# A change to a kernel

A Trainium2 kernel in raw Bass. Each change is traced through the code before it is run; then its result is given, and at the end why.

## The inputs

From the reference program:

~~~python
kernel_name = 'mk_prb_d4_jaxref_r8_d48a6e'
~~~

The reference program's inputs, by name, type and shape:

~~~text
L0_attn_x: float32 [4, 512, 128]
L0_attn_Wq: float32 [128, 128]
L0_attn_Wk: float32 [128, 128]
L0_attn_Wv: float32 [128, 128]
L0_attn_Wo: float32 [128, 128]
L0_attn_W_down_kv: float32 [128, 32]
L0_attn_W_up_k: float32 [32, 128]
L0_attn_W_up_v: float32 [32, 128]
L0_ffn_U1: float32 [128, 32]
L0_ffn_V1: float32 [32, 512]
L0_ffn_b1: float32 [512]
L0_ffn_U2: float32 [512, 32]
L0_ffn_V2: float32 [32, 128]
L0_ffn_b2: float32 [128]
L1_attn_u: float32 [128]
L1_attn_W: float32 [384, 128]
L1_attn_b: float32 [384]
L1_attn_gamma: float32 [128]
L1_attn_beta: float32 [128]
L1_ffn_w_gate: float32 [352, 128]
L1_ffn_w_up: float32 [352, 128]
L1_ffn_w_down: float32 [128, 352]
L2_attn_basis_q: float32 [32, 128]
L2_attn_phase_q: float32 [128, 32]
L2_attn_amp_q: float32 [128, 32]
L2_attn_basis_k: float32 [32, 128]
L2_attn_phase_k: float32 [128, 32]
L2_attn_amp_k: float32 [128, 32]
L2_attn_basis_v: float32 [32, 128]
L2_attn_phase_v: float32 [128, 32]
L2_attn_amp_v: float32 [128, 32]
L2_attn_basis_o: float32 [32, 128]
L2_attn_phase_o: float32 [128, 32]
L2_attn_amp_o: float32 [128, 32]
L2_ffn_router_w: float32 [128, 32]
L2_ffn_w_gate: float32 [32, 128, 96]
L2_ffn_w_up: float32 [32, 128, 96]
L2_ffn_w_down: float32 [32, 96, 128]
L2_ffn_sh_gate: float32 [128, 256]
L2_ffn_sh_up: float32 [128, 256]
L2_ffn_sh_down: float32 [256, 128]
L2_ffn_sh_gate_w: float32 [128, 1]
L3_attn_wq: float32 [128, 128]
L3_attn_bq: float32 [128]
L3_attn_wk: float32 [128, 128]
L3_attn_bk: float32 [128]
L3_attn_wv: float32 [128, 128]
L3_attn_bv: float32 [128]
L3_attn_wo: float32 [128, 128]
L3_attn_bo: float32 [128]
L3_attn_rot_cos: float32 [512, 4]
L3_attn_rot_sin: float32 [512, 4]
L3_ffn_Wg: float32 [128, 16]
L3_ffn_W1: float32 [16, 128, 256]
L3_ffn_b1: float32 [16, 256]
L3_ffn_W11: float32 [16, 128, 256]
L3_ffn_b11: float32 [16, 256]
L3_ffn_W2: float32 [16, 256, 128]
L3_ffn_b2: float32 [16, 128]
L3_ffn_Ws1: float32 [128, 512]
L3_ffn_bs1: float32 [512]
L3_ffn_Ws11: float32 [128, 512]
L3_ffn_bs11: float32 [512]
L3_ffn_Ws2: float32 [512, 128]
L3_ffn_bs2: float32 [128]
~~~

## The kernel

This version passes the check below. Parts that the changes do not touch are left out, as marked.

~~~python
import numpy as np
from contextlib import ExitStack
import concourse.bass as bass
from concourse import mybir
F32 = mybir.dt.float32
BF16 = mybir.dt.bfloat16
I32 = mybir.dt.int32
ALU = mybir.AluOpType
ACT = mybir.ActivationFunctionType
AX = mybir.AxisListType
NB, S, D = 4, 512, 128
NT = NB * S // 128
H, DH = 16, 8
C0 = 10000.0
MAGIC = 12582912.0
NEG = -3.0e38
CH2 = 26
CH3 = 36
class Queues:
    def __init__(self, nc, ctx):
        self.nc, self.ctx = nc, ctx
        self.names = ("pe", "dve", "act", "pool", "sp")
        self.sem = {n: ctx.enter_context(nc.semaphore("q_" + n)) for n in self.names}
        self.count = {n: 0 for n in self.names}
        self.todo = {n: [] for n in self.names}
        self.seen = {n: {} for n in self.names}
# ... lines 27 to 45 left out
    def _put(self, en, fn, deps, inc):
        waits = self._waits(en, deps)
        def go(e):
            for sem, val in waits:
                e.wait_ge(sem, val)
            ins = fn(e)
            if inc is not None:
                ins.then_inc(*inc)
        self.todo[en].append(go)
    def call(self, en, fn, *deps):
        self.wait_only(en, *deps)
        self.todo[en].append(fn)
    def last(self, en):
        return (en, self.sem[en], self.count[en]) if self.count[en] else None
    def op(self, en, fn, *deps):
        self.count[en] += 1
        self._put(en, fn, deps, (self.sem[en], 1))
        return (en, self.sem[en], self.count[en])
    def quiet(self, en, fn, *deps):
        self._put(en, fn, deps, None)
    def group(self, name):
        return [name, self.ctx.enter_context(self.nc.semaphore("d_" + name)), 0]
    def dma(self, en, grp, out, in_, *deps, **kw):
        grp[2] += 16
        self._put(en, lambda e: e.dma_start(out, in_, **kw), deps, (grp[1], 16))
        return (grp[0], grp[1], grp[2])
    def wait_only(self, en, *deps):
        waits = self._waits(en, deps)
        def go(e):
            for sem, val in waits:
                e.wait_ge(sem, val)
        self.todo[en].append(go)
    def run(self, block):
        @block.tensor
        def _(e):
            for f in self.todo["pe"]:
                f(e)
        @block.vector
        def _(e):
            for f in self.todo["dve"]:
                f(e)
        @block.scalar
        def _(e):
            for f in self.todo["act"]:
                f(e)
        @block.gpsimd
        def _(e):
            for f in self.todo["pool"]:
                f(e)
        @block.sync
        def _(e):
            for f in self.todo["sp"]:
                f(e)
def program(nc, T, out):
    with ExitStack() as ctx:
        build(nc, ctx, T, out)
def build(nc, ctx, T, out):
    q = Queues(nc, ctx)
    def sb(name, shape, dt=F32):
        return ctx.enter_context(nc.sbuf_tensor(name, shape, dt))
    def dve(fn, *deps, chain=True):
        return q.op("dve", fn, *deps, q.last("dve") if chain else None)
    def act(fn, *deps, chain=True):
        return q.op("act", fn, *deps, q.last("act") if chain else None)
    def pool(fn, *deps, chain=True):
        return q.op("pool", fn, *deps, q.last("pool") if chain else None)
    def pe(fn, *deps):
        return q.op("pe", fn, *deps)
    def peq(fn, *deps):
        q.quiet("pe", fn, *deps)
    def mm(o, l, r, st=True, sp=True):
        return lambda e: e.matmul(o, l, r, start=st, stop=sp)
    def copy(en, o, i, *deps, chain=True):
        if en == "act":
            return act(lambda e: e.copy(o, i), *deps, chain=chain)
        if en == "pool":
            return pool(lambda e: e.tensor_copy(o, i), *deps, chain=chain)
        return dve(lambda e: e.tensor_copy(o, i), *deps, chain=chain)
    def tt(o, a, b, op, *deps, chain=True):
        return dve(lambda e: e.tensor_tensor(o, a, b, op), *deps, chain=chain)
    def ts(o, a, s1, s2, op0, op1, *deps, chain=True):
        if op1 is None:
            return dve(lambda e: e.tensor_scalar(o, a, s1, None, op0), *deps, chain=chain)
        return dve(lambda e: e.tensor_scalar(o, a, s1, s2, op0, op1), *deps, chain=chain)
    def stt(o, a, s, b, op0, op1, *deps, chain=True):
        return dve(lambda e: e.scalar_tensor_tensor(out=o, in0=a, scalar=s, in1=b, op0=op0, op1=op1),
                   *deps, chain=chain)
    def actf(o, i, f, *deps, chain=True, **kw):
        return act(lambda e: e.activation(o, i, f, **kw), *deps, chain=chain)
    X = sb("X", [128, NT, D])
    XN = sb("XN", [128, NT, D])
    XT = sb("XT", [128, NB * S])
    YT = XN[:, :, :].rearrange("p n d -> p (n d)")
    RA = sb("RA", [128, 22528])
    RB = sb("RB", [128, 13824])
    PR = [RA[:, 12288 + 2048 * i:12288 + 2048 * i + 2048].rearrange("p (a k) -> p a k", a=4) for i in range(5)]
# ... lines 142 to 146 left out
    QK = sb("QK", [128, 2, 512])
# ... lines 148 to 153 left out
    R = sb("R", [128, 512])
# ... lines 155 to 162 left out
    rs = sb("rs", [128, NT])
    W4 = sb("W4", [128, 4, 128])
    W5 = sb("W5", [128, 3, 128])
    wsm = sb("wsm", [128, 512])
# ... lines 167 to 169 left out
    PS = ctx.enter_context(nc.psum_tensor("PS", [128, 8, 512], F32))
    bank = [PS[:, i, :] for i in range(8)]
    free = [[] for _ in range(8)]
# ... lines 173 to 202 left out
    Y = RB[:, 2048:4096].rearrange("p (u j k) -> p u j k", u=2, j=2)
# ... lines 204 to 210 left out
    d_ones = nc.dram_tensor("d_ones", (3, 4, 512), BF16, kind="Internal").ap()
    t_ones = q.dma("sp", q.group("ones"), d_ones.rearrange("c h t -> (c h t)").rearrange("(p k) -> p k", p=128), oneb[:, 0:48], t_on1)
    NT2, NT3 = 96, 48
    xd = [nc.dram_tensor(f"xd{i}", (n * 128, 128), F32, kind="Internal").ap() for i, n in enumerate((NT2, NT3))]
    yd = [nc.dram_tensor(f"yd{i}", (n * 128, 128), F32, kind="Internal").ap() for i, n in enumerate((NT2, NT3))]
# ... lines 216 to 222 left out
    def stats(src, deps):
        for n in range(NT):
            dve(lambda e, n=n: e.bn_stats(st[:, n, :], src[:, n, :]), deps, chain=False)
        t = q.last("dve")
        for n in range(NT):
            dve(lambda e, n=n: e.bn_aggr(mv[:, n, :], st[:, n, :]), t, chain=False)
        t = ts(sd[:, :], mv[:, :, 1], 1e-5, None, ALU.add, None)
        t = act(lambda e: e.sqrt(sd[:, :], sd[:, :]), t)
        return dve(lambda e: e.reciprocal(rs[:, :], sd[:, :]), t)
    def norm(src, dst, deps):
        t = stats(src, deps)
        toks = []
        for n in range(NT):
            toks.append(ts(dst[:, n, :], src[:, n, :], mv[:, n, 0:1], rs[:, n:n + 1], ALU.subtract, ALU.mult, t, chain=False))
        return toks
    def transpose4(bk, srcs, deps):
        for j, s in enumerate(srcs):
            fn = lambda e, j=j, s=s: e.transpose(bank[bk][0:s.shape[-1], j * 128:j * 128 + s.shape[0]], s, ident[0:s.shape[0], 0:s.shape[0]])
            if j == len(srcs) - 1:
                t = pe(fn, deps, free[bk], t_c)
            else:
                peq(fn, deps, free[bk], t_c)
        return t
    def to_features(src, dst, toks, more=None):
        res = []
        for i in range(4):
            bk = 4 + i
            t = transpose4(bk, [src[:, 4 * i + j, :] for j in range(4)], toks[4 * i:4 * i + 4])
            t = copy("act" if i % 2 else "dve", dst[:, 512 * i:512 * i + 512], bank[bk], t, more, chain=False)
            free[bk] = [t]
            res.append(t)
        return res
    xl = [[] for _ in range(NT)]
    def back_to_x(b, src, dep, bk):
        t = transpose4(bk, [src[:, 128 * j:128 * j + 128] for j in range(4)], [dep])
        xv = X[:, 4 * b:4 * b + 4, :].rearrange("p n d -> p (n d)")
        t2 = tt(xv, bank[bk], xv, ALU.add, t, xl[4 * b:4 * b + 4])
        free[bk] = [t2]
        for j in range(4):
            xl[4 * b + j] = [t2]
        return t, t2
    scr = [nc.dram_tensor(f"scr{i}", (128, 3, 2, 512), BF16, kind="Internal").ap() for i in range(8)]
    scr3 = [nc.dram_tensor(f"scr3{i}", (8, 3, 2, 16, 16, 32), BF16, kind="Internal").ap() for i in range(4)]
    def split_to_dram(layer, b, toks):
        g1 = q.group(f"s{layer * 4 + b}")
        en = pool if layer == 0 else dve
# ... lines 269 to 279 left out
    g_stk = [q.group(f"k{i}") for i in range(4)]
    def stack(layer, n, t_w, wait_buf):
        b, u = n // 4, n % 4
        g2 = g_stk[u]
        for c in range(9):
            for w in range(2):
# ... lines 286 to 288 left out
                else:
                    src = scr3[b][:, part, w, 4 * u:4 * u + 4, :, :].rearrange("d h g t -> d h (g t)")
                t_r = q.dma("sp", g2, stk[8 * c:8 * c + 8, u, w, :, :], src, t_w, wait_buf)
        if layer:
            t_r = q.dma("sp", g2, stk[72:75, u, 1, :, :], d_ones, t_ones, wait_buf)
        return t_r
    def spin(g):
        try:
            next(g)
            return True
        except StopIteration:
            return False
# ... lines 301 to 307 left out
        t2 = dve(lambda e: e.reciprocal(rl[:, :, :], v[:, :, :, 8]), t, st.get("rl"), chain=False)
# ... lines 309 to 312 left out
        free[7] = [t3]
# ... lines 314 to 322 left out
        free[7] = [t]
# ... lines 324 to 327 left out
    def turn():
        turns[0] = 6 - turns[0]
        return turns[0]
    def attention(layer, prep, finish, begin, rate=0.0, moe=None):
# ... lines 332 to 345 left out
        def unit(n):
            return (n // 4) % 4, n % 4
# ... lines 348 to 402 left out
        def exps0(n, u):
            pb, nb = n % 3, n % 4
            for j in range(2):
                qt = 2 * u + j
                t4 = actf(PR[pb][:, qt, :], Y[:, u, j, :], ACT.Exp, st[("y", u)], p_free[pb], chain=False, bias=nm[:, nb, qt:qt + 1])
            exp_t.setdefault(n, []).append(t4)
            y_free[u] = t4
            nm_free[(nb, u)] = t4
# ... lines 411 to 425 left out
        def stage0(n, k):
            for u in range(2):
                if n < total:
                    scores0(n, u)
                if 0 <= k < total:
                    turn0(k, u)
                if n < total:
                    exps0(n, u)
                for kt in (2 * u, 2 * u + 1):
                    value_matmuls(k, kt)
        def rowmax(n, qt):
            u, h = unit(n)
            g = n // 4
            bk = turn()
            t = pe(mm(bank[bk], stk[0:72, u, 0, h, 128 * qt:128 * qt + 128], stk[0:72, u, 1, h, :]), ready[n // 4], free[bk])
            c = 4 * (n % 4) + qt
            t = dve(lambda e: e.tensor_reduce(nmx[:, g % 3, c:c + 1], bank[bk], AX.X, ALU.max, negate=True),
                    t, nm_free.get(g % 3), chain=False)
            free[bk] = [t]
            st["nm"] = t
            if n % 4 == 3 and qt == 3:
                loading.append(maxima(g))
        def weights(n, kt):
            u, h = unit(n)
            bk = 1 + 4 * (kt % 2)
            t = pe(mm(bank[bk], stk[0:75, u, 1, h, 128 * kt:128 * kt + 128], stk[0:75, u, 0, h, :]), m_ready[n // 4], free[bk])
            t = actf(PR[n % 5][:, kt, :], bank[bk], ACT.Exp, t, slot_free[n % 5], chain=False)
            free[bk] = [t]
            evac_t.setdefault(n, []).append(t)
            st_free[n // 4] = q.last("pe")
        def stage2(n, k):
            for i in range(4):
                if n < total:
                    rowmax(n, i)
                if 0 <= k < total:
                    weights(k, i)
                value_matmuls(k, i)
                advance(rate)
        def advance(n):
            st["credit"] += n
            while st["credit"] >= 1.0:
                st["credit"] -= 1.0
                for m in moe:
                    spin(m)
        def load(b):
            old = st.get("tw")
            for x in prep(b, st):
                if st.get("tw") is not old:
                    written[b] = st["tw"]
                    while st["n"] < 16 * (b - 1) + lag:
                        yield
                yield
            written[b] = st["tw"]
            vready[b] = st["tv"]
        lag = 2 if layer == 0 else 8
        nslot = 6 if layer == 0 else 5
        slots = (lambda n: pt_slot[n % 6]) if layer == 0 else (lambda n: PR[n % 5])
        st["credit"] = 0.0
        st["n"] = 0
        for x in load(0):
            pass
        ready[0] = stack(lidx, 0, written[0], list(begin))
        yield
        for n in range(total + lag + 2):
            k = n - lag
            st["n"] = n
            if n < total:
                if n % 16 == 1 and n // 16 + 1 < 4:
                    loading.append(load(n // 16 + 1))
                u = n // 4 + 1
                if n % 4 == 0 and u < 16:
                    ready[u] = stack(lidx, u, written[u // 4], [st_free.get(u - 4), begin])
            (stage0 if layer == 0 else stage2)(n, k)
            for gs in (running, loading):
                for g in list(gs):
                    if not spin(g):
                        gs.remove(g)
        while running:
            for g in list(running):
                if not spin(g):
                    running.remove(g)
        for m in moe or ():
            while spin(m):
                pass
    tn = norm(X, XN, [t_x])
    xt = to_features(XN, XT, tn)
    t_wkv = tt(W4[:, 1, :], W4[:, 1, :], W4[:, 2, :], ALU.add, t_c)
    def bs(b):
        return slice(512 * b, 512 * b + 512)
# ... lines 515 to 518 left out
    for b in range(4):
        t = pe(mm(bank[0][0:32, :], U1, XT[:, bs(b)]), xt[b], t_w0, free[0])
        tp = copy("dve", R[0:32, :], bank[0][0:32, :], t, tprev)
        free[0] = [tp]
# ... lines 523 to 532 left out
        free[3] = [t]
        t2 = copy("dve", OT4[0:32, :], R[32:64, :], t, tprev)
# ... lines 535 to 537 left out
        free[0] = [t]
# ... lines 539 to 544 left out
        free[7] = [t1]
        yield
        t = pe(mm(bank[7], W4[:, 1, :], XT[:, bs(b)]), t_wkv, free[7])
        t2 = copy("act", R[:, :], bank[7], t, st.get("r"), tprev)
        free[7] = [t2]
# ... lines 550 to 552 left out
        t2 = copy("act", lat, bank[7][0:32, :], t, st.get("lat"))
        free[7] = [t2]
        yield
        t = pe(mm(bank[7], Wuk, lat), t2, free[7])
        t3 = copy("act", QK[:, 1, :], bank[7], t)
        free[7] = [t3]
# ... lines 559 to 565 left out
        free[7] = [tv]
# ... lines 567 to 569 left out
    def finish0(b, dep, state):
        t = pe(mm(bank[7], W4[:, 3, :], OTf[:, :]), dep, free[7])
        state["otf"] = t
        t = tt(fin[:, :], bank[7], YT[:, bs(b)], ALU.add, t, state.get("fin"))
        free[7] = [t]
        yield
        t, t2 = back_to_x(b, fin, t, 7)
        state["fin"] = t
        xdone.append(t2)
# ... lines 579 to 614 left out
    tn = norm(X, XN, [xdone])
    XM = RA[:, 16640:18688].rearrange("p (n d) -> p n d", n=16)
# ... lines 617 to 622 left out
        free[bk] = [t]
# ... lines 624 to 627 left out
    free[0] = [t_wt1]
# ... lines 629 to 632 left out
    SC = RA[:, 16400:16432].rearrange("p (u k) -> p u k", u=2)
# ... lines 634 to 688 left out
        free[0] = [t]
# ... lines 690 to 692 left out
    free[0] = [t_wq]
# ... lines 694 to 721 left out
        free[6] = [t]
        back_to_x(b, fin, t, 7)
    x1 = q.last("dve")
    pe1, act1, dve1 = q.last("pe"), q.last("act"), q.last("dve")
# ... lines 726 to 736 left out
    rw = wsm[:, 0:33]
# ... lines 738 to 747 left out
        t_w2a = q.dma("sp", g_w2a, am[:, 32 * i:32 * i + 32], T["L2_attn_amp_" + n])
    tn = norm(X, XN, [x1])
    xt = to_features(XN, XT, tn)
    TWO_PI = 2.0 * np.pi
# ... lines 752 to 770 left out
    t_wt2 = copy("dve", woT2[:, :], bank[0][0:32, 128:256], tp)
    tp = transpose4(1, [bas[0:96, 0, :], bas[0:32, 1, :]], [t_w2a])
    copy("dve", baT2[:, 0:96], bank[1][:, 0:96], tp)
    t_wt2 = copy("dve", baT2[:, 96:128], bank[1][:, 128:160], tp)
    free[0] = free[1] = [t_wt2]
    t_wt2b = q.last("pe")
    resT = R[0:96, :]
    def prep2(b, st):
        buf, w_v = b % 2, st.get(("v", b % 2))
        t = pe(mm(bank[7][0:96, :], baT2[:, 0:96], XT[:, bs(b)]), xt[b], t_wt2, free[7])
        t0 = copy("act", resT[:, :], bank[7][0:96, :], t, st.get("res"))
        free[7] = [t0]
        yield
        t = pe(mm(bank[7], wT2[0:32, :], resT[0:32, :]), t0, free[7])
        t1 = act(lambda e: e.mul(QK[:, 0, :], bank[7], DH ** -0.5), t, st.get("qk"))
        free[7] = [t1]
        yield
        t = pe(mm(bank[7], wT2[32:64, :], resT[32:64, :]), free[7])
        t3 = copy("act", QK[:, 1, :], bank[7], t)
        free[7] = [t3]
        tq, st["tw"] = split_to_dram(1, b, [t1, t3, st.get("parts")])
        st["qk"], st["parts"] = tq, st["tw"]
        yield
        for j in range(4):
            t = pe(mm(bank[7][:, 128 * j:128 * j + 128], resT[64:96, 128 * j:128 * j + 128], wT2[64:96, :]), free[7])
        st["res"] = t
        tv = copy("dve", V9[:, buf, :, :, 0:8], bank[7].rearrange("p (a h d) -> p a h d", a=4, d=8), t, w_v)
        free[7] = [tv]
        st["tv"] = tv
    x2 = []
    def finish2(b, dep, state):
        t = pe(mm(bank[7][0:32, :], baT2[:, 96:128], OTf[:, :]), dep, free[7])
        state["otf"] = t
        t = copy("dve", lat, bank[7][0:32, :], t, state.get("lat"))
        free[7] = [t]
        yield
        t = pe(mm(bank[7], woT2[:, :], lat), t, free[7])
        state["lat"] = t
        t = copy("act", fin[:, :], bank[7], t, state.get("fin"))
        free[7] = [t]
        yield
        t, t2 = back_to_x(b, fin, t, 7)
        state["fin"] = t
        x2.append(t2)
    begin2, beside2 = [pe1, act1, dve1], []
    att2 = attention(2, prep2, finish2, begin2, 2.2, beside2)
    next(att2)
    IDX = RA[:, 8192:8256].bitcast(I32).rearrange("p (n j) -> p n j", j=4)
    WJ = RA[:, 8256:8320].rearrange("p (n j) -> p n j", j=4)
    TE = RA[0:1, 8320:8416].bitcast(I32)
    SG = RA[:, 8416:8432]
    XG = RA[:, 8448:9216].rearrange("p (u t k) -> p u t k", u=3, t=2)
    XGT = RA[:, 9216:9472].rearrange("p (u k) -> p u k", u=2)
    HB = RA[:, 9472:9984].rearrange("p (u k) -> p u k", u=2)
    HT = RA[:, 9984:10496].rearrange("p (u c k) -> p u c k", u=2, c=2)
    YO = RA[:, 10496:10880].rearrange("p (u k) -> p u k", u=3)
    BI = RA[0:54, 10880:11136].bitcast(BF16)
    SELB = RA[0:54, 11136:12288].bitcast(BF16)
    LG = RA[:, 12288:14336]
    RT = RA[0:33, 14336:14848]
    VS = RA[:, 14848:15360]
    EQ = RA[:, 15360:15872]
    MB = RA[:, 15872:16128].bitcast(BF16)
    MC = RA[:, 16128:16416].bitcast(BF16)
    CN = RA[:, 16416:16544].rearrange("p (u e) -> p u e", u=4)
    CM = RA[0:1, 16640:19712]
    V8 = RA[:, 19712:19840].rearrange("p (n e) -> p n e", n=16)
    def routing(ne, k, w, ncol, ntile, wdeps, xt, prior, extra):
        L = LG[:, 0:16 * 40].rearrange("p (n e) -> p n e", n=16)
        E = LG[:, 640:640 + 16 * 36].rearrange("p (n e) -> p n e", n=16)
        M = LG[:, 1280:1280 + 16 * 40].rearrange("p (n e) -> p n e", n=16)
        M8 = LG[:, 1920:2048].rearrange("p (n e) -> p n e", n=16)
        ex = 8 - k
        for n in range(16):
            t = pe(mm(bank[2][:, 33 * (n % 8):33 * (n % 8) + ncol], XT[:, 128 * n:128 * n + 128], w), wdeps, xt, free[2])
            if n % 8 == 7:
                t = copy("dve", L[:, n - 7:n + 1, 0:ncol], bank[2][:, 0:264].rearrange("p (n e) -> p n e", n=8)[:, :, 0:ncol], t, prior)
                free[2] = [t]
        if ncol > ne:
            t = actf(E[:, :, ne], L[:, :, ne], ACT.Sigmoid, t)
            ts(SG[:, :], E[:, :, ne], 0.5, None, ALU.mult, None, t)
# ... lines 852 to 858 left out
        tt(M[:, :, 0:ne], L[:, :, 0:ne], M[:, :, 0:ne], ALU.not_equal)
        t = tt(L[:, :, 0:ne], L[:, :, 0:ne], mxv.broadcast_to([128, 16, ne]), ALU.subtract)
        t_e = actf(E[:, :, 0:ne], L[:, :, 0:ne], ACT.Exp, t)
        m3 = M[:, :, 0:ne]
# ... lines 863 to 867 left out
        for n in range(16):
            t = tt(mc[:, ne * (n + 1):ne * (n + 2)], mc[:, ne * n:ne * (n + 1)], mb[:, ne * n:ne * (n + 1)], ALU.add)
        pe(mm(bank[2][:, 0:16 * ne], trib[:, :], mb, True, False), t, t_tri, free[2])
        t_r = pe(mm(bank[2][:, 0:16 * ne], oneb[:, :], mc[:, 0:16 * ne], False, True), t_on1)
        t = pe(mm(bank[3][:, 0:ne], oneb[:, :], mc[:, 16 * ne:17 * ne]), free[3])
        til, inc, bas_, on_ = [CN[:, i, 0:ne] for i in range(4)]
        t = ts(til, bank[3][:, 0:ne], 1.0 / 128.0, 0.49609375, ALU.mult, ALU.add, t)
        free[3] = [t]
        ts(til, til, MAGIC, None, ALU.add, None)
        ts(til, til, MAGIC, None, ALU.subtract, None)
        dve(lambda e: e.memset(on_, 1.0))
        dve(lambda e: e.tensor_tensor_scan(inc, on_, til, 0.0, ALU.mult, ALU.add))
        tt(bas_, inc, til, ALU.subtract)
        ts(bas_, bas_, 128.0, 1.0, ALU.mult, ALU.add)
        vs = VS[:, 0:16 * ne].rearrange("p (n e) -> p n e", e=ne)
        t = tt(vs, bank[2][:, 0:16 * ne].rearrange("p (n e) -> p n e", e=ne), bas_.unsqueeze(1).broadcast_to([128, 16, ne]), ALU.add, t_r)
        free[2] = [t]
        t = tt(vs, vs, m3, ALU.mult)
        for n in range(16):
            dve(lambda e, n=n: e.max(V8[:, n, :], vs[:, n, :]), t, chain=False)
        ts(EQ[:, 0:16 * k].rearrange("p (n j) -> p n j", j=k), V8[:, :, 0:k], -1.0, None, ALU.add, None)
        t_ix = copy("dve", IDX[:, :, 0:k], EQ[:, 0:16 * k].rearrange("p (n j) -> p n j", j=k))
        cm = CM[:, 0:ntile * ne].rearrange("p (i e) -> p i e", e=ne)
        tt(cm, irow[0:1, 0:ntile].unsqueeze(2).broadcast_to([1, ntile, ne]), inc[0:1, :].unsqueeze(1).broadcast_to([1, ntile, ne]), ALU.is_ge)
        dve(lambda e: e.tensor_reduce(EQ[0:1, 0:ntile], cm, AX.X, ALU.add))
        ts(EQ[0:1, 0:ntile], EQ[0:1, 0:ntile], float(ne - 1), None, ALU.min, None)
        t_te = copy("dve", TE[:, 0:ntile], EQ[0:1, 0:ntile])
        ev = E[:, :, 0:ne]
        tt(ev, ev, m3, ALU.mult, t_e)
        dve(lambda e: e.tensor_reduce(sd[:, :], ev, AX.X, ALU.add))
        dve(lambda e: e.reciprocal(rs[:, :], sd[:, :]))
        t_w = tt(ev, ev, rs[:, :].unsqueeze(2).broadcast_to([128, 16, ne]), ALU.mult)
        eq = EQ[:, 0:16 * ne].rearrange("p (n e) -> p n e", e=ne)
        for j in range(k):
            tt(eq, vs, V8[:, :, j:j + 1].broadcast_to([128, 16, ne]), ALU.is_equal)
            tt(eq, eq, ev, ALU.mult)
            dve(lambda e, j=j: e.tensor_reduce(WJ[:, :, j], eq, AX.X, ALU.add))
        t = ts(WJ[:, :, 0:k], WJ[:, :, 0:k], 0.5, None, ALU.mult, None)
        if extra is not None:
            for i in range(4):
                t2 = transpose4(2 + i % 2, [E[:, 4 * i + j, 0:ne] for j in range(4)], [t_w])
                t2 = copy("act", RT[0:ne, :], bank[2 + i % 2][0:ne, :], t2, q.last("pe"))
                free[2 + i % 2] = [t2]
                for j in range(4):
                    n = 4 * i + j
                    peq(mm(bank[4][:, 128 * j:128 * j + 128], RT[0:ne, 128 * j:128 * j + 128], extra[0], True, False), t2, free[4])
                    t3 = pe(mm(bank[4][:, 128 * j:128 * j + 128], extra[1], extra[2], False, True), extra[3])
                xv = X[:, 4 * i:4 * i + 4, :].rearrange("p n d -> p (n d)")
                t3 = tt(xv, bank[4], xv, ALU.add, t3, xl[4 * i:4 * i + 4])
                free[4] = [t3]
                for j in range(4):
                    xl[4 * i + j] = [t3]
        return [t_ix, t_te, t]
    beg3 = [pe1, act1, dve1, t_wt2, t_wt2b]
    g_w3a = q.group("w3a")
    for i, n in enumerate("qkvo"):
        q.dma("sp", g_w3a, W4[:, i, :], T["L3_attn_w" + n], beg3)
    brow = row1[:, 0:512]
    for i, n in enumerate("qkv"):
        q.dma("sp", g_w3a, brow[:, 128 * i:128 * i + 128], T["L3_attn_b" + n].rearrange("(p c) -> p c", p=1))
    wg3 = wsm[:, 64:80]
    q.dma("sp", g_w3a, wg3, T["L3_ffn_Wg"], beg3)
    BFt = RA[0:18, 19840:20352]
    BPt = RA[0:18, 20352:21120].bitcast(BF16).rearrange("p (c k) -> p c k", c=3)
    SLt = RA[0:54, 21120:22272]
    g_b3 = q.group("b3")
    for c, n in enumerate(("1", "11")):
        q.dma("sp", g_b3, BFt[0:16, 256 * c:256 * c + 256], T["L3_ffn_b" + n], beg3)
        q.dma("sp", g_b3, BFt[16:18, 256 * c:256 * c + 256], T["L3_ffn_bs" + n].rearrange("(s i) -> s i", s=2), beg3)
    t_sl = None
    for i in range(2):
        t = q.dma("sp", g_b3, SLt, T["k_sel3"][:, 1152 * i:1152 * i + 1152], beg3, t_sl)
        t_sl = pool(lambda e, i=i: e.tensor_copy(SELB[:, 1152 * i:1152 * i + 1152], SLt[:, :]), t)
    t_b3 = t
    t = pool(lambda e: e.tensor_copy(BPt[:, 0, :], BFt[:, :]), t_b3)
    t = pool(lambda e: e.tensor_tensor(BFt[:, :], BFt[:, :], BPt[:, 0, :], ALU.subtract), t)
    t = pool(lambda e: e.tensor_copy(BPt[:, 1, :], BFt[:, :]), t)
    t = pool(lambda e: e.tensor_tensor(BPt[:, 2, :], BFt[:, :], BPt[:, 1, :], ALU.subtract), t)
    d_b3 = nc.dram_tensor("d_b3", (3, 18, 512), BF16, kind="Internal").ap()
    g_b3b = q.group("b3b")
    t = q.dma("sp", g_b3b, d_b3.rearrange("c e k -> e c k"), BPt[:, :, :], t)
    t_b3 = q.dma("sp", g_b3b, BI, d_b3.rearrange("c e k -> (c e) k"), t)
    b2w = W5[0:16, 2, :]
    q.dma("sp", g_w3a, b2w, T["L3_ffn_b2"], beg3)
    bo_, bs2_ = wsm[0:1, 96:224], wsm[0:1, 224:352]
    q.dma("sp", g_w3a, bo_, T["L3_attn_bo"].rearrange("(p c) -> p c", p=1))
    q.dma("sp", g_w3a, bs2_, T["L3_ffn_bs2"].rearrange("(p c) -> p c", p=1))
    rc, rsn = bsm[:, 20:24], bsm[:, 24:28]
    q.dma("sp", g_w3a, rc, T["L3_attn_rot_cos"][511:512, :].broadcast_to([128, 4]))
    t_w3a = q.dma("sp", g_w3a, rsn, T["L3_attn_rot_sin"][511:512, :].broadcast_to([128, 4]))
    g_sc = q.group("sc")
    g_xg = [q.group(f"xg{i}") for i in range(3)]
    g_yo = [q.group(f"yo{i}") for i in range(3)]
    g_ga = [q.group(f"ga{i}") for i in range(6)]
    def scatter(d, n, j, *deps):
        g_sc[2] += 16
        q._put("pool", lambda e: e.indirect_dma_start(d, bass.IndirectOffsetOnAxis(ap=IDX[:, n, j:j + 1], axis=0), XN[:, n, :], None),
               deps, (g_sc[1], 16))
        return (g_sc[0], g_sc[1], g_sc[2])
    def gather(g, o, d, n, j, *deps):
        g[2] += 16
        q._put("pool", lambda e: e.indirect_dma_start(o, None, d, bass.IndirectOffsetOnAxis(ap=IDX[:, n, j:j + 1], axis=0)),
               deps, (g[1], 16))
        return (g[0], g[1], g[2])
    def experts(lx, k, ntile, nexp, ff, dn0, shared, gate, bias, t_r, deps, after, slow):
        t_ix, t_te, t_wj = t_r
        nsh = len(shared)
        items = shared + list(range(ntile))
        xg_free, xgt_free, hb_free, ht_free, yo_free = [None] * 3, [None] * 2, [None] * 2, [None] * 2, [None] * 3
        xg_t, xgt_t, hb_t, vals = {}, {}, {}, {}
        sc = [(n, j) for n in range(16) for j in range(k)]
        t_sc = [None]
        stores = []
        def rows(r):
            if r < ntile:
                u = r // 2 % 3
                xg_t[r] = xg_t[r + 1] = q.dma("sp", g_xg[u], XG[:, u, :, :], xd[lx][128 * r:128 * r + 256, :].rearrange("(t p) d -> p t d", p=128), t_sc[0], xg_free[u])
        def turned(i):
            if i >= len(items) or i < nsh:
                return
            r = i - nsh
            u = r // 2 % 3
            def offsets(e):
                v = nc.values_load(TE[0:1, r:r + 1], engines=[mybir.EngineType.PE], min_val=0, max_val=nexp - 1,
                                   skip_runtime_bounds_check_because="a count of experts, cut to the last one on the chip")
                vals[i] = (e.snap(v * (2 * ff)), e.snap(v * (128 * ((ff + 127) // 128)) + dn0), e.snap(v * 128) if bias is not None else None)
            q.call("pe", offsets, t_te)
            t = pe(lambda e: e.transpose(bank[2][:, 0:128], XG[:, u, r % 2, :], ident[:, :]), xg_t[r], free[2])
# ... lines 996 to 998 left out
        def hidden(i):
            if i >= len(items):
                return
            bk = 3 + i % 2
            if i < nsh:
                n, wgu, f, be = items[i][0], items[i][1], items[i][2], items[i][4]
                lhs = XT[:, 128 * n:128 * n + 128]
                t = pe(mm(bank[bk][:, 0:2 * f], lhs, wgu, True, bias is None), deps, free[bk])
                if bias is not None:
                    t = pe(mm(bank[bk][:, 0:2 * f], SELB[:, 128 * be:128 * be + 128], BI[:, :], False, True))
            else:
                f = ff
                lhs = XGT[:, i % 2, :]
                t = pe(lambda e: e.matmul(bank[bk][:, 0:2 * f], lhs, RB[:, bass.ds(vals[i][0], 2 * f)], start=True, stop=bias is None),
                       deps, xgt_t[i], free[bk])
                if bias is not None:
                    t = pe(lambda e: e.matmul(bank[bk][:, 0:2 * f], SELB[:, bass.ds(vals[i][2], 128)], BI[:, :], start=False, stop=True))
                xgt_free[i % 2] = t
            h = HB[:, i % 2, 0:f]
            hb_t[i] = [t, actf(h, bank[bk][:, 0:f], ACT.Tanh, t, hb_free[i % 2], chain=False, scale=0.5)]
        def gated(i):
            if i >= len(items):
                return
            bk = 3 + i % 2
            f = items[i][2] if i < nsh else ff
            h = HB[:, i % 2, 0:f]
            t = hb_t[i]
            t2 = stt(h, h, 1.0, bank[bk][:, 0:f], ALU.add, ALU.mult, t, chain=False)
            t2 = tt(h, h, bank[bk][:, f:2 * f], ALU.mult, t2, chain=False)
            free[bk] = [t[1], t2]
            hb_t[i] = t2
        def hturned(i):
            f = items[i][2] if i < nsh else ff
            m = min(f, 128)
            for c in range(0, f, 128):
                fn = lambda e, c=c: e.transpose(bank[2][0:m, c:c + 128], HB[:, i % 2, c:c + m], ident[:, :])
                t = pe(fn, hb_t[i], free[2])
            hb_free[i % 2] = t
            nc_ = (f + 127) // 128
            t = copy("act", HT[0:m, i % 2, 0:nc_, :], bank[2][0:m, 0:128 * nc_].rearrange("p (c k) -> p c k", k=128), t, ht_free[i % 2], chain=False)
            free[2] = [t]
            hb_t[i] = t
        def down(i):
            f = items[i][2] if i < nsh else ff
            m = min(f, 128)
            nc_ = (f + 127) // 128
            for c in range(nc_):
                if i < nsh:
                    fn = mm(bank[3 + i % 2][:, 0:128], HT[0:m, i % 2, c, :], items[i][3][c], c == 0, c == nc_ - 1)
                else:
                    def fn(e, c=c):
                        return e.matmul(bank[3 + i % 2][:, 0:128], HT[0:m, i % 2, c, :], RB[0:m, bass.ds(vals[i][1] + 128 * c, 128)], start=c == 0, stop=c == nc_ - 1)
                t = pe(fn, hb_t[i], free[3 + i % 2])
            ht_free[i % 2] = t
            if i < nsh:
                n = items[i][0]
                t = stt(X[:, n, :], bank[3 + i % 2][:, 0:128], gate(n), X[:, n, :], ALU.mult, ALU.add, t, xl[n], chain=False)
                xl[n] = [t]
            else:
                r = i - nsh
                t = copy("dve", YO[:, i % 3, :], bank[3 + i % 2][:, 0:128], t, yo_free[i % 3], chain=False)
                yo_free[i % 3] = q.dma("sp", g_yo[i % 3], yd[lx][128 * r:128 * r + 128, :], YO[:, i % 3, :], t)
            free[3 + i % 2] = [t]
        hidden(0)
        yield
        gated(0)
        yield
        for i in range(len(items)):
            left = nsh - 5 - i
            for _ in range(-(-len(sc) // left) if left > 0 else len(sc)):
                t_sc[0] = scatter(xd[lx], *sc.pop(0), t_ix, t_zero, deps)
            r = i - nsh + 4
            if r >= 0 and r % 2 == 0:
                rows(r)
            hturned(i)
            yield
            for _ in range(slow if i < nsh - 4 else 0):
                yield
            hidden(i + 1)
            yield
            gated(i + 1)
            turned(i + 2)
            yield
            down(i)
            yield
        after(q.last("pe"))
        bufs = [XG[:, i, 0, :] for i in range(3)] + [YO[:, i, :] for i in range(3)]
        buf_free = [[xg_free, yo_free]] * 6
        n_ = 0
        for n in range(16):
            for j in range(k):
                u = n_ % 6
                t = gather(g_ga[u], bufs[u], yd[lx], n, j, buf_free[u])
                t = stt(X[:, n, :], bufs[u], WJ[:, n, j:j + 1], X[:, n, :], ALU.mult, ALU.add, t, t_wj, xl[n], chain=False)
                xl[n] = [t]
                buf_free[u] = t
                n_ += 1
                yield
    w3gu = RB[:, 0:9216].rearrange("p (e i) -> p e i", e=18)
    w3d = RB[:, 9216:13824].rearrange("p (c k) -> p c k", k=128)
    g_w3 = q.group("w3")
    w3_t = []
    def load_w3(t):
        for i, (n, shn) in enumerate((("W1", "Ws1"), ("W11", "Ws11"))):
            q.dma("sp", g_w3, w3gu[:, 16:18, 256 * i:256 * i + 256], T["L3_ffn_" + shn].rearrange("h (s i) -> h s i", s=2), t)
            q.dma("sp", g_w3, w3gu[:, 0:16, 256 * i:256 * i + 256], T["L3_ffn_" + n].rearrange("e h i -> h e i"), t)
        q.dma("sp", g_w3, w3d[:, 32:36, :], T["L3_ffn_Ws2"].rearrange("(c p) h -> p c h", p=128), t)
        w3_t.append(q.dma("sp", g_w3, w3d[:, 0:32, :], T["L3_ffn_W2"].rearrange("e i h -> (e i) h").rearrange("(c p) h -> p c h", p=128), t))
    for n in range(16):
        xl[n] = [tn[n]]
    t_r = routing(32, 4, rw, 33, NT2, [t_w2a], xt, [pe1], None)
    shared2 = [(n, s2gu, 256, [s2d[:, c, :] for c in range(2)], None) for n in range(16)]
    moe2 = experts(0, 4, NT2, 32, 96, 6656, shared2, lambda n: SG[:, n:n + 1], None, t_r, [t_w2, xt, tn], lambda t: load_w3(t), 3)
    begin2.extend(q.last(n) for n in ("pe", "dve", "act", "pool"))
    beside2.append(moe2)
    for _ in att2:
        pass
    pe2 = q.last("pe")
    pe2b, act2b, dve2b = q.last("pe"), q.last("act"), q.last("dve")
    tn = norm(X, XN, [xl])
    xt = to_features(XN, XT, tn)
    wT3 = wT[:, 256:512].rearrange("p (c k) -> p c k", c=2)
    wr3 = wT[:, 0:256].rearrange("p (c k) -> p c k", c=2)
    rtm = RA[:, 22272:22528]
    br3 = row1[:, 512:768]
    ones = R[0:1, :]
    t_on = pool(lambda e: e.memset(ones, 1.0), pe2b)
    tp = transpose4(0, [W4[:, i, :] for i in range(4)], [t_w3a])
    copy("dve", fin[:, 0:256], bank[0][:, 0:256], tp)
    t = copy("dve", wT[:, 256:512], bank[0][:, 256:512], tp)
    free[0] = [t]
    def rope(dst, src, np_):
        s4 = src.rearrange("p (g j r) -> p g j r", j=4, r=2)
        d4 = dst.rearrange("p (g j r) -> p g j r", j=4, r=2)
        t4 = rtm[0:np_, 0:128].rearrange("p (g j) -> p g j", j=4)
        cb = rc[0:np_, :].unsqueeze(1).broadcast_to([np_, 32, 4])
        sb_ = rsn[0:np_, :].unsqueeze(1).broadcast_to([np_, 32, 4])
        re, im = s4[:, :, :, 0], s4[:, :, :, 1]
        tt(t4, im, sb_, ALU.mult)
        tt(d4[:, :, :, 0], re, cb, ALU.mult)
        tt(d4[:, :, :, 0], d4[:, :, :, 0], t4, ALU.subtract)
        tt(t4, im, cb, ALU.mult)
        tt(d4[:, :, :, 1], re, sb_, ALU.mult)
        return tt(d4[:, :, :, 1], d4[:, :, :, 1], t4, ALU.add)
    rope(wT[:, 0:256], fin[:, 0:256], 128)
    t_wr = rope(br3, brow[:, 0:256], 1)
    t_bs = tt(bo_, bo_, bs2_, ALU.add)
    def prep3(b, st):
        buf, w_v = b % 2, st.get(("v", b % 2))
        t1 = None
        for w in range(2):
            peq(mm(bank[7], wr3[:, w, :], XT[:, bs(b)], True, False), xt[b], t_wr, t_on, free[7])
            t = pe(mm(bank[7], br3[:, 128 * w:128 * w + 128], ones[:, :], False, True))
            sc = 1.0 / float(np.float32(np.sqrt(8))) if w == 0 else 1.0
            t1 = act(lambda e, w=w, sc=sc: e.mul(QK[:, w, :], bank[7], sc), t, st.get("qk"))
            free[7] = [t1]
            yield
        tq, st["tw"] = split_to_dram(2, b, [t1, st.get("parts")])
        st["qk"], st["parts"] = tq, st["tw"]
        yield
        for j in range(4):
            peq(mm(bank[7][:, 128 * j:128 * j + 128], XT[:, 512 * b + 128 * j:512 * b + 128 * j + 128], wT3[:, 0, :], True, False), free[7])
            t = pe(mm(bank[7][:, 128 * j:128 * j + 128], ones[:, 0:128], brow[:, 256:384], False, True))
        v7 = bank[7].rearrange("p (a k g d) -> p a k g d", a=4, k=4, g=4)
        vo = V9[:, buf, :, :, :].rearrange("p k (a r) s -> p a k r s", r=4)
        first = True
        for r in range(4):
            for g in range(4):
                tv = copy("dve" if r % 2 else "act", vo[32 * g:32 * g + 32, :, :, r, 0:8], v7[32 * r:32 * r + 32, :, :, g, :], t, w_v, chain=False)
        free[7] = [q.last("dve"), q.last("act")]
        st["tv"] = [q.last("dve"), q.last("act")]
    x3 = []
    def finish3(b, dep, state):
        t = pe(mm(bank[7], wT3[:, 1, :], OTf[:, :]), dep, free[7])
        state["otf"] = t
        t = copy("act", fin[:, :], bank[7], t, state.get("fin"))
        free[7] = [t]
        yield
        t, t2 = back_to_x(b, fin, t, 7)
        state["fin"] = t
        x3.append(t2)
    begin3, beside3 = [pe2b, act2b, dve2b], []
    att3 = attention(3, prep3, finish3, begin3, 1.6, beside3)
    next(att3)
    for n in range(16):
        xl[n] = [tn[n]]
    t_r = routing(16, 2, wg3, 16, NT3, [t_w3a], xt, [pe2b, t_sl], (b2w, ones[:, 0:128], bo_, [t_on, t_bs]))
    shared3 = [(n, w3gu[:, 16 + s_, :], 256, [w3d[:, 32 + 2 * s_ + c, :] for c in range(2)], 16 + s_) for n in range(16) for s_ in range(2)]
    moe3 = experts(1, 2, NT3, 16, 256, 9216, shared3, lambda n: 0.5, True, t_r, [w3_t, t_b3, t_sl, xt, tn], lambda t: None, 0)
    begin3.extend(q.last(n) for n in ("pe", "dve", "act", "pool"))
    beside3.append(moe3)
    for _ in att3:
        pass
    return store(q, nc, ctx, out, X, [xl])
def store(q, nc, ctx, out, X, deps):
    g = q.group("out")
    t = q.dma("sp", g, out.rearrange("b s d -> (b s) d").rearrange("(n p) d -> p n d", p=128), X[:, :, :], deps)
    q.wait_only("sp", t)
    block = ctx.enter_context(nc.Block())
    q.run(block)
_INS = ['L0_attn_x', 'L0_attn_Wq', 'L0_attn_Wk', 'L0_attn_Wv', 'L0_attn_Wo', 'L0_attn_W_down_kv', 'L0_attn_W_up_k',
# ... lines 1200 to 1204 left out
        'L2_ffn_sh_up', 'L2_ffn_sh_down', 'L2_ffn_sh_gate_w', 'L3_attn_wq', 'L3_attn_bq', 'L3_attn_wk', 'L3_attn_bk',
        'L3_attn_wv', 'L3_attn_bv', 'L3_attn_wo', 'L3_attn_bo', 'L3_attn_rot_cos', 'L3_attn_rot_sin', 'L3_ffn_Wg',
        'L3_ffn_W1', 'L3_ffn_b1', 'L3_ffn_W11', 'L3_ffn_b11', 'L3_ffn_W2', 'L3_ffn_b2', 'L3_ffn_Ws1', 'L3_ffn_bs1',
        'L3_ffn_Ws11', 'L3_ffn_bs11', 'L3_ffn_Ws2', 'L3_ffn_bs2']
def constants():
    i = np.arange(S, dtype=np.float32)
    decay = np.exp(np.float32(-0.01 * 0.01) * np.abs(i[:, None] - i[None, :])).astype(np.float32)
    sel3 = (np.arange(18 * 128)[None, :] // 128 == np.arange(54)[:, None] % 18).astype(np.float32)
    tri = np.triu(np.ones((128, 128), np.float32), 1)
    iota = np.arange(96, dtype=np.float32)[None, :]
    return {"k_ident": np.eye(128, dtype=np.float32), "k_decay": decay, "k_tri": tri, "k_iota": iota, "k_sel3": sel3}
def kernel(**inputs):
    import numpy as _np
# ... lines 1218 to 1222 left out
    for name in _INS:
        a = _np.ascontiguousarray(inputs[name])
        arrays[f"in_{name}"] = a
        args[name] = nc.dram_tensor(f"in_{name}", a.shape, _mybir.dt.from_np(a.dtype), kind="ExternalInput").ap()
    for name, a in constants().items():
        arrays[name] = a
        args[name] = nc.dram_tensor(name, a.shape, _mybir.dt.from_np(a.dtype), kind="ExternalInput").ap()
    o = nc.dram_tensor("out_0", (NB, S, D), _mybir.dt.float32, kind="ExternalOutput").ap()
# ... lines 1231 to 1234 left out
~~~

## The check

Each version is built for the chip and then run in the instruction-level simulator with its race detector on. The run must end, and the outputs must be finite and agree with the reference within bounds. A version can fail by a data race, a semaphore race, a deadlock, NaN or inf, wrong values, a read of memory that it has not written, or a refusal by the build. The simulator fills memory that was never written with NaN and refuses most reads of bytes that still belong to an earlier tile. The race detector takes semaphore waits and drains, with what follows from them, as order. Queue order serves between TensorE's matmuls and transposes, except in the row-tile case below; on another engine it does not order a compute instruction's write after an earlier compute instruction's read, whatever the distance. It also counts as data races, when nothing orders them, two engines on one PSUM bank and 32-partition quadrant, reads included; two matmuls from different row tiles of one tiling mode into one bank and quadrant; and two Pool instructions in which different Q7 cores both read or both write the same 16 partitions, the cores being counted from each operand's start partition. A wait on an engine's compute instruction covers its earlier compute instructions. Most reads of SBUF or PSUM bytes last written under another tensor's name are refused, padding included.

## Change 1, to the kernel above

~~~diff
--- before.py
+++ after.py
@@ -477,7 +477,7 @@
                 yield
             written[b] = st["tw"]
             vready[b] = st["tv"]
-        lag = 2 if layer == 0 else 8
+        lag = 2 if layer == 0 else 6
         nslot = 6 if layer == 0 else 5
         slots = (lambda n: pt_slot[n % 6]) if layer == 0 else (lambda n: PR[n % 5])
         st["credit"] = 0.0
@@ -813,7 +813,7 @@
         state["fin"] = t
         x2.append(t2)
     begin2, beside2 = [pe1, act1, dve1], []
-    att2 = attention(2, prep2, finish2, begin2, 2.2, beside2)
+    att2 = attention(2, prep2, finish2, begin2, 2.44, beside2)
     next(att2)
     IDX = RA[:, 8192:8256].bitcast(I32).rearrange("p (n j) -> p n j", j=4)
     WJ = RA[:, 8256:8320].rearrange("p (n j) -> p n j", j=4)
@@ -827,7 +827,6 @@
     BI = RA[0:54, 10880:11136].bitcast(BF16)
     SELB = RA[0:54, 11136:12288].bitcast(BF16)
     LG = RA[:, 12288:14336]
-    RT = RA[0:33, 14336:14848]
     VS = RA[:, 14848:15360]
     EQ = RA[:, 15360:15872]
     MB = RA[:, 15872:16128].bitcast(BF16)
@@ -835,7 +834,7 @@
     CN = RA[:, 16416:16544].rearrange("p (u e) -> p u e", u=4)
     CM = RA[0:1, 16640:19712]
     V8 = RA[:, 19712:19840].rearrange("p (n e) -> p n e", n=16)
-    def routing(ne, k, w, ncol, ntile, wdeps, xt, prior, extra):
+    def routing(ne, k, w, ncol, ntile, wdeps, xt, prior):
         L = LG[:, 0:16 * 40].rearrange("p (n e) -> p n e", n=16)
         E = LG[:, 640:640 + 16 * 36].rearrange("p (n e) -> p n e", n=16)
         M = LG[:, 1280:1280 + 16 * 40].rearrange("p (n e) -> p n e", n=16)
@@ -896,27 +895,13 @@
         tt(ev, ev, m3, ALU.mult, t_e)
         dve(lambda e: e.tensor_reduce(sd[:, :], ev, AX.X, ALU.add))
         dve(lambda e: e.reciprocal(rs[:, :], sd[:, :]))
-        t_w = tt(ev, ev, rs[:, :].unsqueeze(2).broadcast_to([128, 16, ne]), ALU.mult)
+        tt(ev, ev, rs[:, :].unsqueeze(2).broadcast_to([128, 16, ne]), ALU.mult)
         eq = EQ[:, 0:16 * ne].rearrange("p (n e) -> p n e", e=ne)
         for j in range(k):
             tt(eq, vs, V8[:, :, j:j + 1].broadcast_to([128, 16, ne]), ALU.is_equal)
             tt(eq, eq, ev, ALU.mult)
             dve(lambda e, j=j: e.tensor_reduce(WJ[:, :, j], eq, AX.X, ALU.add))
         t = ts(WJ[:, :, 0:k], WJ[:, :, 0:k], 0.5, None, ALU.mult, None)
-        if extra is not None:
-            for i in range(4):
-                t2 = transpose4(2 + i % 2, [E[:, 4 * i + j, 0:ne] for j in range(4)], [t_w])
-                t2 = copy("act", RT[0:ne, :], bank[2 + i % 2][0:ne, :], t2, q.last("pe"))
-                free[2 + i % 2] = [t2]
-                for j in range(4):
-                    n = 4 * i + j
-                    peq(mm(bank[4][:, 128 * j:128 * j + 128], RT[0:ne, 128 * j:128 * j + 128], extra[0], True, False), t2, free[4])
-                    t3 = pe(mm(bank[4][:, 128 * j:128 * j + 128], extra[1], extra[2], False, True), extra[3])
-                xv = X[:, 4 * i:4 * i + 4, :].rearrange("p n d -> p (n d)")
-                t3 = tt(xv, bank[4], xv, ALU.add, t3, xl[4 * i:4 * i + 4])
-                free[4] = [t3]
-                for j in range(4):
-                    xl[4 * i + j] = [t3]
         return [t_ix, t_te, t]
     beg3 = [pe1, act1, dve1, t_wt2, t_wt2b]
     g_w3a = q.group("w3a")
@@ -943,15 +928,26 @@
     t = pool(lambda e: e.tensor_tensor(BFt[:, :], BFt[:, :], BPt[:, 0, :], ALU.subtract), t)
     t = pool(lambda e: e.tensor_copy(BPt[:, 1, :], BFt[:, :]), t)
     t = pool(lambda e: e.tensor_tensor(BPt[:, 2, :], BFt[:, :], BPt[:, 1, :], ALU.subtract), t)
+    B2 = W5[0:54, 2, 0:64].bitcast(BF16)
+    g_bu = q.group("bu")
+    BFu = RA[0:18, 22272:22400]
+    BPu = RA[0:18, 19456:19648].bitcast(BF16).rearrange("p (c k) -> p c k", c=3)
+    q.dma("sp", g_bu, BFu[0:16, :], T["L3_ffn_b2"], beg3)
+    q.dma("sp", g_bu, BFu[16:17, :], T["L3_ffn_bs2"].rearrange("(p c) -> p c", p=1), beg3)
+    t_b2 = q.dma("sp", g_bu, BFu[17:18, :], T["L3_attn_bo"].rearrange("(p c) -> p c", p=1), beg3)
+    t2 = pool(lambda e: e.tensor_tensor(BFu, BFu, BFu, ALU.add), t_b2)
+    t2 = pool(lambda e: e.tensor_copy(BPu[:, 0, :], BFu), t2)
+    t2 = pool(lambda e: e.tensor_tensor(BFu, BFu, BPu[:, 0, :], ALU.subtract), t2)
+    t2 = pool(lambda e: e.tensor_copy(BPu[:, 1, :], BFu), t2)
+    t2 = pool(lambda e: e.tensor_tensor(BPu[:, 2, :], BFu, BPu[:, 1, :], ALU.subtract), t2)
+    d_b2 = nc.dram_tensor("d_b2", (3, 18, 128), BF16, kind="Internal").ap()
+    g_b2 = q.group("b2")
+    t2 = q.dma("sp", g_b2, d_b2.rearrange("c e k -> e c k"), BPu, t2)
+    t_b2 = q.dma("sp", g_b2, B2, d_b2.rearrange("c e k -> (c e) k"), t2, beg3)
     d_b3 = nc.dram_tensor("d_b3", (3, 18, 512), BF16, kind="Internal").ap()
     g_b3b = q.group("b3b")
     t = q.dma("sp", g_b3b, d_b3.rearrange("c e k -> e c k"), BPt[:, :, :], t)
     t_b3 = q.dma("sp", g_b3b, BI, d_b3.rearrange("c e k -> (c e) k"), t)
-    b2w = W5[0:16, 2, :]
-    q.dma("sp", g_w3a, b2w, T["L3_ffn_b2"], beg3)
-    bo_, bs2_ = wsm[0:1, 96:224], wsm[0:1, 224:352]
-    q.dma("sp", g_w3a, bo_, T["L3_attn_bo"].rearrange("(p c) -> p c", p=1))
-    q.dma("sp", g_w3a, bs2_, T["L3_ffn_bs2"].rearrange("(p c) -> p c", p=1))
     rc, rsn = bsm[:, 20:24], bsm[:, 24:28]
     q.dma("sp", g_w3a, rc, T["L3_attn_rot_cos"][511:512, :].broadcast_to([128, 4]))
     t_w3a = q.dma("sp", g_w3a, rsn, T["L3_attn_rot_sin"][511:512, :].broadcast_to([128, 4]))
@@ -1042,12 +1038,20 @@
             f = items[i][2] if i < nsh else ff
             m = min(f, 128)
             nc_ = (f + 127) // 128
+            o = bank[3 + i % 2][:, 0:128]
+            if bias is not None:
+                if i < nsh:
+                    fn = mm(o, SELB[:, 128 * items[i][4]:128 * items[i][4] + 128], B2, True, False)
+                else:
+                    fn = lambda e: e.matmul(o, SELB[:, bass.ds(vals[i][2], 128)], B2, start=True, stop=False)
+                peq(fn, free[3 + i % 2])
             for c in range(nc_):
+                first = c == 0 and bias is None
                 if i < nsh:
-                    fn = mm(bank[3 + i % 2][:, 0:128], HT[0:m, i % 2, c, :], items[i][3][c], c == 0, c == nc_ - 1)
+                    fn = mm(o, HT[0:m, i % 2, c, :], items[i][3][c], first, c == nc_ - 1)
                 else:
-                    def fn(e, c=c):
-                        return e.matmul(bank[3 + i % 2][:, 0:128], HT[0:m, i % 2, c, :], RB[0:m, bass.ds(vals[i][1] + 128 * c, 128)], start=c == 0, stop=c == nc_ - 1)
+                    def fn(e, c=c, first=first):
+                        return e.matmul(o, HT[0:m, i % 2, c, :], RB[0:m, bass.ds(vals[i][1] + 128 * c, 128)], start=first, stop=c == nc_ - 1)
                 t = pe(fn, hb_t[i], free[3 + i % 2])
             ht_free[i % 2] = t
             if i < nsh:
@@ -1084,16 +1088,19 @@
         after(q.last("pe"))
         bufs = [XG[:, i, 0, :] for i in range(3)] + [YO[:, i, :] for i in range(3)]
         buf_free = [[xg_free, yo_free]] * 6
-        n_ = 0
-        for n in range(16):
-            for j in range(k):
-                u = n_ % 6
-                t = gather(g_ga[u], bufs[u], yd[lx], n, j, buf_free[u])
-                t = stt(X[:, n, :], bufs[u], WJ[:, n, j:j + 1], X[:, n, :], ALU.mult, ALU.add, t, t_wj, xl[n], chain=False)
+        pairs = [(n, j) for n in range(16) for j in range(k)]
+        got = []
+        for i in range(len(pairs) + 6):
+            if i >= 6:
+                n, j = pairs[i - 6]
+                u = i % 6
+                t = stt(X[:, n, :], bufs[u], WJ[:, n, j:j + 1], X[:, n, :], ALU.mult, ALU.add, got[i - 6], t_wj, xl[n], chain=False)
                 xl[n] = [t]
                 buf_free[u] = t
-                n_ += 1
-                yield
+            if i < len(pairs):
+                got.append(gather(g_ga[i % 6], bufs[i % 6], yd[lx], *pairs[i], buf_free[i % 6]))
+            yield
+            yield
     w3gu = RB[:, 0:9216].rearrange("p (e i) -> p e i", e=18)
     w3d = RB[:, 9216:13824].rearrange("p (c k) -> p c k", k=128)
     g_w3 = q.group("w3")
@@ -1106,7 +1113,7 @@
         w3_t.append(q.dma("sp", g_w3, w3d[:, 0:32, :], T["L3_ffn_W2"].rearrange("e i h -> (e i) h").rearrange("(c p) h -> p c h", p=128), t))
     for n in range(16):
         xl[n] = [tn[n]]
-    t_r = routing(32, 4, rw, 33, NT2, [t_w2a], xt, [pe1], None)
+    t_r = routing(32, 4, rw, 33, NT2, [t_w2a], xt, [pe1])
     shared2 = [(n, s2gu, 256, [s2d[:, c, :] for c in range(2)], None) for n in range(16)]
     moe2 = experts(0, 4, NT2, 32, 96, 6656, shared2, lambda n: SG[:, n:n + 1], None, t_r, [t_w2, xt, tn], lambda t: load_w3(t), 3)
     begin2.extend(q.last(n) for n in ("pe", "dve", "act", "pool"))
@@ -1142,7 +1149,6 @@
         return tt(d4[:, :, :, 1], d4[:, :, :, 1], t4, ALU.add)
     rope(wT[:, 0:256], fin[:, 0:256], 128)
     t_wr = rope(br3, brow[:, 0:256], 1)
-    t_bs = tt(bo_, bo_, bs2_, ALU.add)
     def prep3(b, st):
         buf, w_v = b % 2, st.get(("v", b % 2))
         t1 = None
@@ -1178,13 +1184,13 @@
         state["fin"] = t
         x3.append(t2)
     begin3, beside3 = [pe2b, act2b, dve2b], []
-    att3 = attention(3, prep3, finish3, begin3, 1.6, beside3)
+    att3 = attention(3, prep3, finish3, begin3, 1.5, beside3)
     next(att3)
     for n in range(16):
         xl[n] = [tn[n]]
-    t_r = routing(16, 2, wg3, 16, NT3, [t_w3a], xt, [pe2b, t_sl], (b2w, ones[:, 0:128], bo_, [t_on, t_bs]))
+    t_r = routing(16, 2, wg3, 16, NT3, [t_w3a], xt, [pe2b, t_sl])
     shared3 = [(n, w3gu[:, 16 + s_, :], 256, [w3d[:, 32 + 2 * s_ + c, :] for c in range(2)], 16 + s_) for n in range(16) for s_ in range(2)]
-    moe3 = experts(1, 2, NT3, 16, 256, 9216, shared3, lambda n: 0.5, True, t_r, [w3_t, t_b3, t_sl, xt, tn], lambda t: None, 0)
+    moe3 = experts(1, 2, NT3, 16, 256, 9216, shared3, lambda n: 0.5, True, t_r, [w3_t, t_b3, t_b2, t_sl, xt, tn], lambda t: None, 0)
     begin3.extend(q.last(n) for n in ("pe", "dve", "act", "pool"))
     beside3.append(moe3)
     for _ in att3:
~~~

### Trace

Step 1. The hunks in order.
- `lag` for layers 2 and 3 goes from 8 to 6. This touches the loop trips, the `load` pause, and the distance from `rowmax` to `weights`.
- The `moe` rates become 2.44 and 1.5.
- `RT` and the `extra` branch of `routing` go, along with their use of banks 2, 3 and 4 and their updates of `xl`.
- New: `B2` in `W5[0:54, 2, 0:64]`, `BFu` in `RA[0:18, 22272:22400]`, `BPu` in `RA[0:18, 19456:19648]`, groups `bu` and `b2`, DRAM `d_b2`, and five Pool instructions. `b2w`, `bo_`, `bs2_` and `t_bs` go.
- `down` gets a bias matmul into `bank[3 + i % 2]`.
- The gather tail is pipelined six deep over the six `bufs`.
- The call sites drop `extra`, and `moe3` gains `t_b2`.

Step 2. Does lag 6 break slot reuse? `weights(k)` writes `PR[k % 5]` behind `slot_free[k % 5]`, which does not depend on lag. `stack(u)` runs at n = 4u-4 and uses `st_free.get(u - 4)`. The last `weights` of group u-4 runs at n = 4u-13+lag, which is 4u-7 now and 4u-5 before, so the entry is final in time. `load(2)` pauses until n = 16+6 = 22, where k is 16, the same k as before. `maxima(0)` is appended at n = 3 and can be spun at n = 3, 4 and 5 at most, and `weights(0, 0)` at n = 6 needs `m_ready[0]`. The body of `maxima` is left out, so its yield count cannot be checked here.

Step 3. Are the new operands legal? `B2` is 64 fp32 columns seen as 128 bf16 on 54 partitions. `BPu` is 192 fp32 columns, 384 bf16, which is 3 by 128. `BFu` is 128 columns. The Pool instructions use SBUF only. The DMAs that fill `BFu` are fp32 to fp32, and the ones through `d_b2` are bf16 to bf16, so none casts on the SP queue. All 18 rows of `BFu` are written: 0 to 15, then 16, then 17. All 54 rows of `B2` come from `(c e) k`. Nothing here is read unwritten.

Step 4. Is the arithmetic kept? `BFu` is doubled. Routed items are weighted by `WJ`, which is halved, so the b2 term carries the normalised weights. Shared items have gate 0.5, so twice bs2 and twice bo each arrive once. The three bf16 parts are a split of the fp32 value. This agrees with the removed `extra` sum.

Step 5. The bias matmul in `down`: `peq(fn, free[3 + i % 2])` starts the bank with start True, and `first` is False for every later c when `bias` is set, so the later matmuls accumulate. Per the Trainium skill's PSUM page, the first matmul of a group clears the written bits of its bank and quadrants, and the rest add. `free` was set to `[t[1], t2]` by `gated(i)`, so ACT and DVE have left the bank. `B2` and `SELB` are covered by `deps`, which `hidden` awaits earlier on the same PE queue.

Step 6. The gather tail: trip 0 issues gather 0 into `bufs[0]`. Trip 6 queues the DVE instruction on `got[0]`, sets `buf_free[0]`, and then issues gather 6 behind that token. The last trips, i = len(pairs) to len(pairs)+5, only drain. Every reuse of a buffer waits on its reader.

Step 7. `BFu` and `BPu` lie in RA, which carries many views. Which other accesses touch them? `PR` slots 3 and 4 cover RA columns 18432 to 22528. The first ACT write into slot 3 is `weights(3)` at n = 9. By then PE has run `rowmax(4)`, which awaited `ready[1]`. That stack is issued on SP after SP's wait for the `d_b2` write, and it also waits on `begin`, which holds the Pool token. Hence ACT is ordered behind the Pool instructions and behind the DMA's read of `BPu`. `rtm` reuses 22272 onward in layer 3, behind the same chain.

Step 8. The `routing` views are used before that chain exists. `CM = RA[0:1, 16640:19712]`. For layer 2 the call is `routing(32, 4, rw, 33, NT2, ...)` with NT2 = 96, so `cm = CM[:, 0:ntile * ne]` spans 96 × 32 = 3072 columns, 16640 to 19712, on partition 0. `BPu` spans 19456 to 19648 on partitions 0 to 17. On partition 0 all 192 columns of `BPu` lie inside `cm`. The old bias staging, `BFt` from 19840, began after `V8`, which ends at 19840, so it had no such overlap.

Step 9. Does anything order the two? The Pool side waits on `t_b2`, a DMA that waits only on `beg3 = [pe1, act1, dve1, t_wt2, t_wt2b]`. Pool then writes `BPu[:, 0, :]`, `BPu[:, 1, :]` and `BPu[:, 2, :]`, and an SP DMA reads `BPu` into `d_b2`. The DVE side is the `tt(cm, ..., ALU.is_ge)` write and the `tensor_reduce` that reads `cm`. Its printed waits come from `[t_w2a], xt, [pe1]`, `t_tri`, `t_on1` and its own chain. None of these is a token of the new Pool instructions, of `g_bu` or of `g_b2`. Layer 3's call passes `t_sl` in `prior`; layer 2's does not.

Step 10. Could the order come indirectly? `next(att2)` ran `load(0)` and the first stack before these instructions were queued, so its tokens come before them. `begin2.extend` happens after `routing` and orders only instructions queued later. In the other direction, no new Pool instruction or DMA waits on `routing`, whose DVE instructions are counted after `dve1`. Some lines of `routing` are left out, but its parameters no longer carry any Pool token from this staging. The engines are unsynchronized without a semaphore, as the Trainium skill's overview says. The write-write pair (Pool and DVE) and the DMA read against the DVE write are both open.

Step 11. The remaining places: the removed `extra` block took with it only its own waits on banks 2 to 4, and X now gets its bias through `down`. In layer 3 `ones` is still written by `t_on` and awaited in `prep3`. `wg3` and `brow` are still loaded on `g_w3a`.

Step 12. The overlap of `BPu` with `CM` on partition 0 is fixed by the addresses, and no printed wait orders the Pool writes or the `d_b2` DMA with the DVE writes of `cm`. If the timing collides, values would also be damaged, either the bias parts of row 0 or the tile-to-expert table. The unordered access comes first, in layer 2's routing. The unseen yield count of `maxima` is the only other doubt. The forecast is a data race.

Verdict before the run: it fails with a data race (chance of passing: 5 in 100).

### Result

The version failed with a data race.

~~~text
RaceCondition: Single-core race (core 0)
WRITE(RA) without proper synchronization with prior op READ(RA) which is DVE instruction #2445, but this WRITE is only synchronized with DVE instructions through #2358.
Prior Instruction I-14699 : DVE TensorReduce wait:S[q_dve]>=2188 out=[dt.float32@RA_set+15360:[[22528, 1], [1, 96]]] in=[dt.float32@RA_set+16640:[[22528, 1], [32, 96], [1, 32]]] op=AluOpType.add axis=AxisListType.X  update:S[q_dve]++1
Current Instruction I-23114 :  PL TensorCopy wait:S[q_pool]>=32 out=[dt.bfloat16@RA_set+38912:[[45056, 18], [1, 128]]] in=[dt.float32@RA_set+22272:[[22528, 18], [1, 128]]]  update:S[q_pool]++1
~~~

## Trying a fix

Steps 8 and 9 found this. The prior read is DVE #2445, the `tensor_reduce` over `cm` at column 16640. The current write is Pool's first `BPu` copy, bf16 38912 or column 19456, synchronised with DVE only through #2358. Passing `t_b2` to layer 2's `routing` orders staging first and keeps every address.

~~~diff
--- before.py
+++ after.py
@@ -1114,5 +1114,5 @@
     for n in range(16):
         xl[n] = [tn[n]]
-    t_r = routing(32, 4, rw, 33, NT2, [t_w2a], xt, [pe1])
+    t_r = routing(32, 4, rw, 33, NT2, [t_w2a], xt, [pe1, t_b2])
     shared2 = [(n, s2gu, 256, [s2d[:, c, :] for c in range(2)], None) for n in range(16)]
     moe2 = experts(0, 4, NT2, 32, 96, 6656, shared2, lambda n: SG[:, n:n + 1], None, t_r, [t_w2, xt, tn], lambda t: load_w3(t), 3)
~~~

The logit copy on DVE now waits for 32 on group `b2`. That counts the `d_b2` write, which reads `BPu` behind all five Pool instructions, and the `B2` load. The later writes of `cm` follow in the DVE chain. None of the staging waits on `routing`, so no cycle appears. The remaining risk is a fault hidden behind this one, in left-out lines such as `maxima` or `value_matmuls` under lag 6; the printed waits show none. Chance of passing: 85 in 100.

The patched version passed the check.

The run confirms the forecast: the DVE wait on `t_b2` ends the race, and nothing hidden behind it showed in the simulator; the patched version was not run on a chip. The patch cures the fault with more order than needed. Both logit copies precede `cm`, and `t_b2` also counts the `B2` load, so layer 2's `routing` gives up its overlap with the staging from the first copy on. No hunk was tested alone.

## Why change 1 failed

The deciding rule, engines ordered only through semaphores, is stated by the Trainium skill's architecture page. Before the change no order between these two users was needed: the bias staging and `CM` held disjoint columns.

A chip is exposed too: that page calls unsynchronised access to one memory a real hazard. A `cm` write that lands on `BPu` before the `d_b2` DMA has read it could corrupt bias row 0, and a Pool write that lands between the `cm` write and its reduce could corrupt the expert table; neither was run.

The trace in hindsight. The forecast was right. Steps 8 and 9 decided it.

Step 10 is false in "no longer": layer 2's call had `[pe1]` and no `extra` before the change too, so its parameters never carried a Pool token from this staging. Step 9's list of printed waits leaves out `free[2]` and `free[3]`, on which the matmuls of `routing` also wait. Step 11 is false in "only its own waits on banks 2 to 4": the removed block also waited on `t_w`, on `extra[3]` and on `xl[4 * i:4 * i + 4]`.

The doubt over the yields of `maxima` rested on left-out lines; the pass of the patched version, which keeps lag 6, settles it for the simulator. The trace named no second fault, and the run showed none.

To carry over. When a change stages data in a new slice of a shared buffer, compare its columns and partitions with every view of that buffer at its largest loop sizes. Where they overlap and one user writes, look for waits that order the users, directly or through other engines.
